# A change to a kernel

A Trainium2 kernel in raw Bass. Each change is traced through the code before it is run; then its result is given, and at the end why.

## The inputs

From the reference program:

~~~python
kernel_name = 'mk_gnn_preln_d2_gnn_r16_b16f2f'
~~~

The reference program's inputs, by name, type and shape:

~~~text
x: float32 [6250, 256]
src: int32 [100000]
dst: int32 [100000]
L0_gnn_W: float32 [3, 256, 256]
L0_gnn_b: float32 [3, 256]
L1_gnn_W1: float32 [256, 256]
L1_gnn_att_src1: float32 [1, 4, 64]
L1_gnn_att_dst1: float32 [1, 4, 64]
L1_gnn_b1: float32 [256]
L1_gnn_W2: float32 [256, 256]
L1_gnn_att_src2: float32 [1, 4, 64]
L1_gnn_att_dst2: float32 [1, 4, 64]
L1_gnn_b2: float32 [256]
~~~

## The kernel

This version passes the check below. Parts that the changes do not touch are left out, as marked.

~~~python
import concourse.bass as bass
from concourse import mybir
from contextlib import ExitStack
F32 = mybir.dt.float32
BF16 = mybir.dt.bfloat16
I32 = mybir.dt.int32
ALU = mybir.AluOpType
ACT = mybir.ActivationFunctionType
AX = mybir.AxisListType
P = 128
N = 6250
E = 100000
C = 256
# ... lines 14 to 17 left out
NT = -(-N // P)
NFULL = N // P
NREST = N - NFULL * P
EC = -(-E // P)
EPAD = EC * P - E
G = 16
GB = 4
NG = -(-(EC + NT - 1) // G)
NG += -NG % GB
S = NG * G
Q = G // 4
SB = -(-(S + 2 * G + 4) // P)
SX = SB * P
OUTSIDE = 50 * P
BIG = 1e30
EPS = 1e-5
SLOPE = 0.2
AW = C + 2 * H
TW = C + H
PW = C + 2 * H
RING = GB * G
U = 64
LAG = NT - 1
AHEAD = 3
OHR = 4
LW = 3 * 2 * H
TB = 7
# ... lines 45 to 55 stand in the diff
        def sb(name, shape, dt=F32):
            return ctx.enter_context(nc.sbuf_tensor(name, shape, dt))
        def sem(name):
            return ctx.enter_context(nc.semaphore(name))
        def dram(name, shape, dt=F32):
            return nc.dram_tensor(name, shape, dt, kind="Internal").ap()
        src_pad = dram("src_pad", (EC, P), I32)
        dst_pad = dram("dst_pad", (EC, P), I32)
        keys = dram("keys", (1, SX * P + 2))
        start_rows = dram("start_rows", (SX, P))
        end_rows = dram("end_rows", (SX, P))
        start_any = dram("start_any", (1, SX))
        end_any = dram("end_any", (1, SX))
        tile_of = dram("tile_of", (1, SX))
        chunk_of = dram("chunk_of", (1, SX), I32)
# ... lines 71 to 73 left out
        ring = sb("ring", [P, RING * AW])
        acc = sb("acc", [P, NT * AW])
        oh = sb("oh", [P, RING * P])
        dloc = sb("dloc", [P, SX])
        sidx = sb("sidx", [P, SX], I32)
        csrc = sb("csrc", [P, KB * P], I32)
        endt = sb("endt", [P, SX])
        tpk = sb("tpk", [1, SX // 4], I32)
        iota = sb("iota", [P, P])
        ident = sb("ident", [P, P])
        ones = sb("ones", [P, P])
        zrow = sb("zrow", [P, AW])
        onorm = sb("onorm", [P, NT])
# ... lines 87 to 89 left out
        bnst = sb("bnst", [P, 2 * 6])
# ... lines 91 to 94 left out
        bias = sb("bias", [P, C])
# ... lines 96 to 117 left out
        t1 = sb("t1", [P, H * G])
# ... lines 119 to 129 left out
        sm4 = sb("sm4", [1, 4 * H + 1])
# ... lines 131 to 134 left out
        main = [ctx.enter_context(nc.psum_tensor(f"main{i}", [P, 512], F32)) for i in range(4)]
        pso = [ctx.enter_context(nc.psum_tensor(f"pso{i}", [P, 512], F32)) for i in range(2)]
        psad = ctx.enter_context(nc.psum_tensor("psad", [P, 512], F32))
        psb = ctx.enter_context(nc.psum_tensor("psb", [P, 512], F32))
        ring3 = ring[:, :].rearrange("p (s w) -> p s w", w=AW)
        acc3 = acc[:, :].rearrange("p (t w) -> p t w", w=AW)
        xr = ring[:, 0:NT * C].rearrange("p (t c) -> p t c", c=C)
        xa = acc[:, 0:NT * C].rearrange("p (t c) -> p t c", c=C)
        x1_in = oh[:, 0:XB * TB * C].rearrange("p (b t c) -> p b t c", b=XB, c=C)
        stat3 = stat[:, :].rearrange("p (t k) -> p t k", k=2)
# ... lines 145 to 147 left out
        ad3 = ad[:, :].rearrange("p (b g k) -> p b g k", b=2, k=LW)
        def hg(ap):
            return ap.rearrange("p (h g) -> p h g", h=H)
        def logits_of(b):
# ... lines 152 to 213 stand in the diff
        def bc(ap, shape):
            return ap.to_broadcast(shape)
        edges_in = sem("edges_in")
        pads_set = sem("pads_set")
        pads_out = sem("pads_out")
        lin_in = sem("lin_in")
        x_in = sem("x_in")
        consts = sem("consts")
        pool_chain = sem("pool_chain")
        dve_chain = sem("dve_chain")
# ... lines 224 to 232 stand in the diff
        rowsT_done = sem("rowsT_done")
        rowsT_read = sem("rowsT_read")
        key_out = sem("key_out")
        key_edge = sem("key_edge")
        flags_ready = sem("flags_ready")
        flags_out = sem("flags_out")
        tiles_out = sem("tiles_out")
        tiles_in = sem("tiles_in")
        steps_ready = sem("steps_ready")
# ... lines 242 to 245 left out
        acc_clear = sem("acc_clear")
        table_stored = sem("table_stored")
        gathered = [sem(f"gathered{j}") for j in range(U)]
        arrived = sem("arrived")
        chunk_rows_in = sem("chunk_rows_in")
        chunk_rowsf = sem("chunk_rowsf")
        chunks_T = sem("chunks_T")
        chunks_T_read = sem("chunks_T_read")
        words_ready = sem("words_ready")
        words_in = sem("words_in")
# ... lines 256 to 298 left out
        ONES_COL = C
# ... lines 300 to 303 left out
        def oh_base(k):
            return k * (S + AHEAD)
        QT = (NG + 2) * Q + 2
        QL = QT + 1
        TURN_AT = (2, 6, 10, 13)
        LOGITS_AT = [max(j // 2, j - 3) for j in range(G)]
        def staged_rows(i, j, width, first=0):
# ... lines 311 to 362 stand in the diff
                             xa[:, q * TB:(q + 1) * TB, :]).then_inc(table_stored, 16)
            def store_stage(table, width, m, before):
                for i in range(0, NI):
                    sp.wait_ge(staged, 2 + m * NT + i * TB + TB)
                    sp.wait_ge(table_stored, 16 * NI * before + i * 16)
                    rows = oh[:, bass.ds((i & 1) * TB * AW, TB * AW)].rearrange("p (t w) -> p t w", w=AW)
                    sp.dma_start(rows_of(table, i, width), rows[:, :, 0:width]).then_inc(table_stored, 16)
            def landed(k, c):
                sp.wait_ge(gathered[c % U], 16 * (k * len(range(c % U, EC, U)) + c // U + 1))
                sp.sem_inc(arrived, 1)
            for k in range(HOPS):
# ... lines 374 to 377 left out
                sp.dma_start(bias[:, :], gb[k:k + 1, :].to_broadcast([P, C])).then_inc(w_in, 16)
# ... lines 379 to 382 left out
                else:
                    sp.wait_ge(added, 4 + HOPS * S)
                    for q in range(NI):
# ... lines 386 to 388 left out
                        if q == 0:
                            sp.dma_start(xr[0:NREST, NFULL, :], x[NFULL * P:N, :]).then_inc(rest_in, 16)
# ... lines 391 to 404 left out
            for l in range(LAYERS):
# ... lines 406 to 437 left out
                if l < LAYERS - 1:
                    for q in range(NI):
                        rows_back(q)
                        sp.wait_ge(back_in, 16 * (NI + l * NI + q + 1))
# ... lines 442 to 449 left out
            for q in range(NI):
# ... lines 451 to 456 left out
                sp.wait_ge(back_in, 16 * (LAYERS * NI + q + 1))
                sp.wait_ge(x1_back, 16 * (q + 1))
            for q in range(NI - XB, NI):
                store_result(q)
            sp.dma_start(out[NFULL * P:N, :], acc3[0:NREST, NFULL, 0:C]).then_inc(stored, 16)
            sp.wait_ge(stored, 16 * (2 * NI + 1))
            sp.wait_ge(table_stored, 16 * NI * (HOPS + LAYERS))
        @block.gpsimd
        def _(pool):
            chain = [0]
            def link(ins):
# ... lines 468 to 475 stand in the diff
                                         base=0, pattern=[[-1, P]], channel_multiplier=1))
            link(nc.gpsimd.memset(ones[:, :], 1.0))
            link(nc.gpsimd.memset(zt, 0.0))
# ... lines 479 to 503 stand in the diff
                    pool.nop(nofuse=True)
                    nc.gpsimd.tensor_copy(acc[:, bass.ds(i * AW, AW)], zrow[:, :]).then_inc(acc_clear, 1)
            def gather_conv(k):
                pool.wait_ge(table_stored, 16 * NI * (k + 1))
                for c in range(0, EC):
                    pool.wait_ge(products_done, CR + k * S + max(c - U + LAG + 1, 0))
                    pool.nop(nofuse=True)
                    pool.indirect_dma_start(ring3[:, c % U, 0:C], None, conv_tab[k],
                                            bass.IndirectOffsetOnAxis(ap=csrc[:, c:c + 1], axis=0)
                                            ).then_inc(gathered[c % U], 16)
            def gather_attn(l):
                pool.wait_ge(table_stored, 16 * NI * (HOPS + l + 1))
                for i in range(0, NG // GB):
                    for j in range(GB * G):
                        pool.wait_ge(products_done, CR + (HOPS + l) * S + i * GB * G + j + 1 - GB * G)
                        pool.nop(nofuse=True)
# ... lines 520 to 529 stand in the diff
                    pool.wait_ge(norm_in, 3)
                if k < HOPS - 1:
                    clear(k)
            pool.wait_ge(stored, 16 * NI)
            clear(HOPS)
            for l in range(LAYERS):
                gather_attn(l)
                pool.wait_ge(nself, l + 1)
                for i in range(0, NI):
                    pool.wait_ge(back_in, 16 * (NI + l * NI) + i * 16 + 16)
                    for j in range(TB):
                        r4 = ring[:, bass.ds((i * TB + j) * C, C)].rearrange("p (h c) -> p h c", h=H)
                        e4 = es[:, bass.ds((i * TB + j) * H, H)].rearrange("p (h o) -> p h o", o=1).to_broadcast([P, H, CH])
                        nc.gpsimd.tensor_tensor(r4, r4, e4, ALU.mult).then_inc(self_ready, 1)
# ... lines 544 to 546 left out
        def _(act):
            chain = [0]
            def link(ins):
                chain[0] += 1
                ins.then_inc(act_chain, 1)
# ... lines 552 to 562 stand in the diff
            root(rstd[:, :], 1)
            root(onorm[:, :], 2)
            act.wait_ge(norm_ready, 1)
# ... lines 566 to 571 stand in the diff
                                     ).then_inc(nb_ready, 1)
            for k in range(HOPS - 1):
                if k == 0:
                    root(inorm[:, :], 3)
                def tiles(i, last):
                    act.wait_ge(table_stored, i * 16 + (16 * (NI * (k + 1)) - 16))
                    for j in range(TB):
# ... lines 579 to 581 left out
                        nc.scalar.activation(staged_rows(i, j, C), tmp[:, (j % 2) * C:(j % 2 + 1) * C], ACT.Relu,
                                             scale=onorm[:, bass.ds(i * TB + j, 1)]).then_inc(staged, 1)
                act.wait_ge(added, 4 + (k + 1) * S)
# ... lines 585 to 589 left out
            act.wait_ge(added, 4 + HOPS * S)
# ... lines 591 to 595 left out
            def feed(m, ready, scaled):
                for i in range(0, NI):
                    for j in range(TB):
# ... lines 599 to 601 left out
                        to, a = nb[:, (j % 2) * C:(j % 2 + 1) * C], acc[:, bass.ds(t * AW, C)]
                        if scaled:
                            nc.scalar.activation(to, a, ACT.Relu, scale=rstd[:, bass.ds(t, 1)],
                                                 bias=nbias[:, bass.ds(t, 1)]).then_inc(nb_ready, 1)
# ... lines 606 to 608 left out
            for l in range(LAYERS):
# ... lines 610 to 618 left out
                def square_quad(col, at):
                    for k in range(4):
                        sq = nc.scalar.activation(oh[:, (at + k) * P:(at + k + 1) * P], iota[:, :], ACT.Square,
                                                  scale=-1.0, bias=dloc[:, col(k)])
# ... lines 623 to 674 left out
        def _(pe):
            pe.wait_ge(consts, 1)
            nc.tensor.matmul(psad[:, 0:NT], zero_b, zero_b[:, 0:NT], start=True, stop=False,
                             skip_group_check=True).then_inc(products_done, CR)
            nc.tensor.matmul(psb[:, 0:2], ident[:, :], ident[:, 0:2], start=True, stop=True).then_inc(hist_done, 2)
            nc.tensor.matmul(psb[:, 0:2], ident[:, :], ident[:, 0:2], start=True, stop=True).then_inc(rows_T, CR)
            nc.tensor.matmul(psb[:, 0:2], ident[:, :], ident[:, 0:2], start=True, stop=True).then_inc(logits_done, 2)
            nc.tensor.matmul(psb[:, 0:2], ident[:, :], ident[:, 0:2], start=True, stop=True).then_inc(projected, 2)
            def hist(first, end):
                for i in range(first, end):
# ... lines 685 to 713 stand in the diff
                    pe.nop(nofuse=True)
                for s in range(0, S):
                    if s % 8 == 0:
                        words = nc.values_load_multi_w_load_instructions(
                            cwords[0:1, s:s + 8], engines=[mybir.EngineType.PE], min_val=0, max_val=(1 << 25) - 1)[1]
                    pe.wait_ge(onehots, oh_base(k) + s + 1)
                    pe.wait_ge(added, k * S + s + 1)
                    pe.wait_ge(arrived, (words[s % 8] & 1023) + (k * EC + 1))
                    pe.nop(nofuse=True)
# ... lines 723 to 728 stand in the diff
                    pe.wait_ge(rows_T_copied, m * NT + i * TB + j + (2 if j == 0 else 1))
                    for b in range(2):
                        mm = nc.tensor.transpose(pso[j % 2][:, b * P:(b + 1) * P],
                                                 nb[:, (j % 2) * C + b * P:(j % 2) * C + (b + 1) * P], ident[:, :])
                    mm.then_inc(rows_T, 1)
                def multiply(i, j):
                    pe.wait_ge(rows_T_copied, m * NT + i * TB + j + 3)
                    pe.wait_ge(proj_read, m * NT + i * TB + j + (2 if j == 0 else 1))
                    for b in range(2):
                        mm = nc.tensor.matmul(main[j % 2][:, 0:width], aT[:, (j % 2) * C + b * P:(j % 2) * C + (b + 1) * P],
                                              weights[:, b * width:(b + 1) * width], start=b == 0, stop=b == 1)
                    mm.then_inc(projected, 1)
# ... lines 741 to 746 left out
            for k in range(HOPS):
                conv(k)
                pe.wait_ge(added, 4 + (k + 1) * S)
                pe.wait_ge(w_in, 32 * (k + 1))
                project(k, wc, C)
            for l in range(LAYERS):
# ... lines 753 to 755 left out
                def turn_quad(n, q):
                    pe.wait_ge(quads_ready, n + (l * QL + q + 1))
                    pe.wait_ge(ohT_copied, n + (l * QT + q + 1))
                    for k in range(4):
                        at = (4 * q + k) % RING
                        mm = nc.tensor.transpose(pso[q % 2][:, k * P:(k + 1) * P],
# ... lines 762 to 767 left out
                def logit_step(n, pk, j):
# ... lines 769 to 772 left out
                    mm = nc.tensor.matmul(psad[:, j * LW:(j + 1) * LW],
# ... lines 774 to 817 left out
                for it in range(0, NG // GB):
                    for b in range(GB):
# ... lines 820 to 822 left out
                        for k in range(G):
# ... lines 824 to 828 left out
                            nc.tensor.matmul(main[k % 4][:, 0:AW], oh[:, (b * G + k) * P:(b * G + k + 1) * P],
                                             ring3[:, b * G + k, :], start=True, stop=True).then_inc(products_done, 1)
# ... lines 831 to 846 left out
        def _(dve):
            chain = [0]
            def link(ins):
                chain[0] += 1
                ins.then_inc(dve_chain, 1)
                dve.wait_ge(dve_chain, chain[0])
            link(nc.vector.memset(sm4[:, :], 0.0))
# ... lines 854 to 857 left out
            nc.vector.memset(alpha[:, :], 0.0).then_inc(expo_ready, GB)
            dve.wait_ge(lin_in, 16)
            link(nc.vector.tensor_scalar(hi_i, lin, 7, None, ALU.arith_shift_right))
# ... lines 861 to 890 stand in the diff
            link(nc.vector.tensor_tensor(cum, pre, ce, ALU.add))
            link(nc.vector.tensor_tensor(cmpt, sid.rearrange("p (b o) -> p b o", o=1).to_broadcast([P, SB, NT]),
                                         cum.rearrange("p (o t) -> p o t", o=1).to_broadcast([P, SB, NT]), ALU.is_ge))
            link(nc.vector.tensor_reduce(ts, cmpt, AX.X, ALU.add))
            link(nc.vector.tensor_tensor(cmpo, cmpt, ov.rearrange("p (o t) -> p o t", o=1).to_broadcast([P, SB, NT]),
                                         ALU.mult))
            link(nc.vector.tensor_reduce(cs, cmpo, AX.X, ALU.add))
            link(nc.vector.tensor_tensor(cs, sid, cs, ALU.subtract))
            link(nc.vector.tensor_scalar(cs, cs, float(EC - 1), 0.0, ALU.min, ALU.max))
            link(nc.vector.tensor_scalar(tsc, ts, float(NT - 1), None, ALU.min))
            link(nc.vector.tensor_scalar(t128, ts, float(P), None, ALU.mult))
            nc.vector.tensor_copy(ci, cs).then_inc(chunks_ready, 1)
            dve.wait_ge(chunks_ready, 1)
            link(nc.vector.tensor_scalar(cslot, ci, U - 1, None, ALU.bitwise_and))
# ... lines 905 to 962 stand in the diff
            for k in (2, 1, 0):
# ... lines 964 to 975 stand in the diff
            def accumulate(t, k, width, s):
                dve.wait_ge(products_done, CR + s + 1)
                dve.wait_ge(added, 4 + s)
                a = acc[:, bass.ds(t * AW, width)]
                nc.vector.tensor_tensor(a, a, main[k][:, 0:width], ALU.add).then_inc(added, 1)
            def conv(k):
                dve.wait_ge(table_stored, 16 * NI * (k + 1))
                if k:
                    dve.wait_ge(onehots, oh_base(k))
                    dve.wait_ge(acc_clear, NT * (k + 1))
                for s in range(AHEAD):
                    onehot(slice(s, s + 1), s)
                for s in range(0, S):
                    if s % 4 == 0:
                        pk = dve.value_load(tpk[0:1, s // 4:s // 4 + 1], min_val=0, max_val=(1 << 24) - 1)
                    dve.wait_ge(products_done, CR + k * S + s)
# ... lines 992 to 997 stand in the diff
                    dve.wait_ge(projected, m * NT + i * TB + j + (2 if j == 0 else 1))
                    nc.vector.tensor_copy(aT[:, (j % 2) * C:(j % 2 + 1) * C], pso[j % 2][:, 0:C]
                                          ).then_inc(rows_T_copied, 1)
# ... lines 1001 to 1022 left out
            for k in range(HOPS):
                conv(k)
                dve.wait_ge(added, 4 + (k + 1) * S)
# ... lines 1026 to 1322 left out
~~~

## The check

Each version is built for the chip and then run in the instruction-level simulator with its race detector on. The run must end, and the outputs must be finite and agree with the reference within bounds. A version can fail by a data race, a semaphore race, a deadlock, NaN or inf, wrong values, a read of memory that it has not written, or a refusal by the build. The simulator fills memory that was never written with NaN and refuses most reads of bytes that still belong to an earlier tile. The race detector takes semaphore waits and drains, with what follows from them, as order. Queue order serves between TensorE's matmuls and transposes, except in the row-tile case below; on another engine it does not order a compute instruction's write after an earlier compute instruction's read, whatever the distance. It also counts as data races, when nothing orders them, two engines on one PSUM bank and 32-partition quadrant, reads included; two matmuls from different row tiles of one tiling mode into one bank and quadrant; and two Pool instructions in which different Q7 cores both read or both write the same 16 partitions, the cores being counted from each operand's start partition. A wait on an engine's compute instruction covers its earlier compute instructions. Most reads of SBUF or PSUM bytes last written under another tensor's name are refused, padding included.

## Change 1, to the kernel above

~~~diff
--- before.py
+++ after.py
@@ -45,11 +45,13 @@
 KB = 7
 NI = NT // TB
 XB = 4
-HB = 17
-NH = EC // (2 * HB)
+HB = 20
+LP = 125
+LC = E // LP
+NH = LC // (2 * HB)
 DVEC = 2 * CH
 CR = 32
-assert EC % (2 * HB) == 0 and NT % TB == 0 and S % 8 == 0 and U > LAG + 1 and S >= EC + NT - 1
+assert LP * LC == E and LC % (2 * HB) == 0 and NT % TB == 0 and S % 8 == 0 and U > LAG + 1 and S >= EC + NT - 1
 def gnn(nc, x, src, dst, gw, gb, w1, as1, ad1, b1, w2, as2, ad2, b2, out):
     ctx = ExitStack()
     with ctx:
@@ -152,62 +154,66 @@
             return (ad3[:, b % 2, :, 0:H].rearrange("p g h -> p h g"), ad3[:, b % 2, :, H:2 * H].rearrange("p g h -> p h g"))
         def slot(b):
             return ring3[:, b * G:(b + 1) * G, :]
-        lin = ring[:, 0:EC].bitcast(I32)
-        lo_i = ring[:, EC:2 * EC].bitcast(I32)
-        hi_i = ring[:, 2 * EC:3 * EC].bitcast(I32)
-        lo_b = ring[:, 3 * EC:3 * EC + EC // 2].bitcast(BF16)
-        hi_b = ring[:, 3 * EC + EC // 2:4 * EC].bitcast(BF16)
-        dlin = ring[:, 4 * EC:5 * EC].bitcast(I32)
-        dlin_f = ring[:, 5 * EC:6 * EC]
-        sgn = ring[:, 6 * EC:7 * EC]
-        o_lo, o_hi = 7 * EC, 7 * EC + HB * P
-        oh_lo = ring[:, o_lo:o_hi].bitcast(BF16).rearrange("p (b k n) -> p b k n", b=2, n=P)
-        oh_hi = ring[:, o_hi:o_hi + HB * NT].bitcast(BF16).rearrange("p (b k n) -> p b k n", b=2, n=NT)
+        lin = ring[:, 0:LC].bitcast(I32)
+        lo_i = ring[:, LC:2 * LC].bitcast(I32)
+        hi_i = ring[:, 2 * LC:3 * LC].bitcast(I32)
+        lo_b = ring[:, 3 * LC:3 * LC + LC // 2].bitcast(BF16)
+        hi_b = ring[:, 3 * LC + LC // 2:4 * LC].bitcast(BF16)
+        o_lo, o_hi = 4 * LC, 4 * LC + HB * P
+        oh_lo = ring[:, o_lo:o_hi].bitcast(BF16).rearrange("p (b n k) -> p b n k", b=2, k=HB)
+        oh_hi = ring[:, o_hi:o_hi + HB * NT].bitcast(BF16).rearrange("p (b n k) -> p b n k", b=2, k=HB)
         o_c = o_hi + HB * NT
-        iota_b = ring[:, o_c:o_c + P // 2].bitcast(BF16)
-        zero_b = ring[:, o_c + P // 2:o_c + P].bitcast(BF16)
-        o_c += P
+        iota_lo = ring[:, o_c:o_c + HB * P // 2].bitcast(BF16).rearrange("p (n k) -> p n k", k=HB)
+        o_c += HB * P // 2
+        iota_hi = ring[:, o_c:o_c + HB * NT // 2].bitcast(BF16).rearrange("p (n k) -> p n k", k=HB)
+        o_c += HB * NT // 2
+        zero_b = ring[:, o_c:o_c + P // 2].bitcast(BF16)
+        o_c += P // 2
+        drow_c = ring[:, o_c:o_c + KB * P].bitcast(I32).rearrange("p (b e) -> p b e", e=P)
+        o_c += KB * P
+        scrap = ring[:, o_c:o_c + C]
+        o_c += C
+        cmpf = ring[:, o_c:o_c + KB * NT]
+        cmpl = ring[:, o_c + KB * NT:o_c + 2 * KB * NT]
+        o_c += 2 * KB * NT
         thr = ring[:, o_c:o_c + NT]
-        cnt = ring[:, o_c + NT:o_c + 2 * NT]
-        bf = ring[:, o_c + 2 * NT:o_c + 3 * NT]
-        bi = ring[:, o_c + 3 * NT:o_c + 4 * NT].bitcast(I32)
-        fl = ring[:, o_c + 4 * NT:o_c + 5 * NT].bitcast(I32)
-        ce = ring[:, o_c + 5 * NT:o_c + 6 * NT].bitcast(I32)
-        ov = ring[:, o_c + 6 * NT:o_c + 7 * NT]
-        pre = ring[:, o_c + 7 * NT:o_c + 8 * NT]
-        cum = ring[:, o_c + 8 * NT:o_c + 9 * NT]
-        zt = ring[:, o_c + 9 * NT:o_c + 10 * NT]
-        o_c += 10 * NT
+        fl = ring[:, o_c + NT:o_c + 2 * NT]
+        ce = ring[:, o_c + 2 * NT:o_c + 3 * NT]
+        ov = ring[:, o_c + 3 * NT:o_c + 4 * NT]
+        pre = ring[:, o_c + 4 * NT:o_c + 5 * NT]
+        cum = ring[:, o_c + 5 * NT:o_c + 6 * NT]
+        zt = ring[:, o_c + 6 * NT:o_c + 7 * NT]
+        o_c += 7 * NT
         sid = ring[:, o_c:o_c + SB]
         ts = ring[:, o_c + SB:o_c + 2 * SB]
         cs = ring[:, o_c + 2 * SB:o_c + 3 * SB]
         ci = ring[:, o_c + 3 * SB:o_c + 4 * SB].bitcast(I32)
         tsc = ring[:, o_c + 4 * SB:o_c + 5 * SB]
-        t128 = ring[:, o_c + 5 * SB:o_c + 6 * SB]
-        sany = ring[:, o_c + 6 * SB:o_c + 7 * SB]
-        eany = ring[:, o_c + 7 * SB:o_c + 8 * SB]
-        cword = ring[:, o_c + 8 * SB:o_c + 9 * SB].bitcast(I32)
-        cslot = ring[:, o_c + 9 * SB:o_c + 10 * SB].bitcast(I32)
-        o_c += 2 * SB
+        cword = ring[:, o_c + 5 * SB:o_c + 6 * SB].bitcast(I32)
+        cslot = ring[:, o_c + 6 * SB:o_c + 7 * SB].bitcast(I32)
         padi = ring[0:1, o_c + 8 * SB:o_c + 8 * SB + P].bitcast(I32)
         strayf = ring[0:1, o_c + 8 * SB + P:o_c + 8 * SB + P + 2]
         o_c += 8 * SB + P + 2
         assert o_c <= RING * AW
-        srow = oh[:, 0:SX].bitcast(I32)
-        drow = oh[:, SX:2 * SX].bitcast(I32)
-        key = oh[:, 2 * SX:2 * SX + SB * (P + 2)].rearrange("p (b e) -> p b e", e=P + 2)
-        o_k = 2 * SX + SB * (P + 2)
+        o_k = OHR * P
+        srow = oh[:, o_k:o_k + SX].bitcast(I32)
+        drow = oh[:, o_k + SX:o_k + 2 * SX].bitcast(I32)
+        key = oh[:, o_k + 2 * SX:o_k + 2 * SX + SB * (P + 2)].rearrange("p (b e) -> p b e", e=P + 2)
+        o_k += 2 * SX + SB * (P + 2)
         srowf = oh[:, o_k:o_k + SX]
         dl = oh[:, o_k + SX:o_k + 2 * SX]
         sfr = oh[:, o_k + 2 * SX:o_k + 3 * SX]
-        assert o_k + 3 * SX <= RING * P
         efr = ohT_room[:, :]
         cmpt = dloc[:, 0:SB * NT].rearrange("p (b t) -> p b t", t=NT)
         cmpo = endt[:, 0:SB * NT].rearrange("p (b t) -> p b t", t=NT)
         trow = oh[0:1, o_k + 3 * SX:o_k + 4 * SX]
         tsum = oh[0:1, o_k + 4 * SX:o_k + 4 * SX + SX // 4]
         crowf = oh[:, o_k + 4 * SX + SX // 4:o_k + 4 * SX + SX // 4 + KB * P]
-        assert o_k + 4 * SX + SX // 4 + KB * P <= RING * P
+        o_k += 4 * SX + SX // 4 + KB * P
+        t128 = oh[:, o_k:o_k + SB]
+        sany = oh[:, o_k + SB:o_k + 2 * SB]
+        eany = oh[:, o_k + 2 * SB:o_k + 3 * SB]
+        assert o_k + 3 * SB <= RING * P
         KL = EC - (KB - 1) * P
         def b3(ap):
             return ap.rearrange("p (b e) -> p b e", e=P)
@@ -224,9 +230,13 @@
         act_chain = sem("act_chain")
         hist_onehots = sem("hist_onehots")
         hist_done = sem("hist_done")
-        dlin_ready = sem("dlin_ready")
+        dst_rows_in = sem("dst_rows_in")
+        ln_stats = sem("ln_stats")
+        hist_iotas = sem("hist_iotas")
+        keys_ready = sem("keys_ready")
         counts_ready = sem("counts_ready")
         counts_sum = sem("counts_sum")
+        counts_read = sem("counts_read")
         chunks_ready = sem("chunks_ready")
         rows_in = sem("rows_in")
         rowsf_ready = sem("rowsf_ready")
@@ -311,52 +321,45 @@
             return oh[:, bass.ds((i & 1) * TB * AW + (j * AW + first), width)]
         def rows_of(tab, i, width):
             return tab.rearrange("(t p) c -> p t c", p=P)[:, bass.ds(i * TB, TB), 0:width]
+        SROW_AT, EROW_AT = 64, 112
         block = ctx.enter_context(nc.Block())
         @block.sync
         def _(sp):
-            sp.dma_start(src_pad.rearrange("a b -> (a b)")[0:E].rearrange("(k f) -> k f", k=16),
-                         src.rearrange("(k f) -> k f", k=16)).then_inc(edges_in, 16)
-            sp.dma_start(dst_pad.rearrange("a b -> (a b)")[0:E].rearrange("(k f) -> k f", k=16),
-                         dst.rearrange("(k f) -> k f", k=16)).then_inc(edges_in, 16)
+            sp.wait_ge(pads_set, 1)
+            sp.dma_start(lin[0:LP, :], src.rearrange("(p f) -> p f", p=LP)).then_inc(lin_in, 16)
+            sp.wait_ge(pads_set, 3)
+            def chunk_rows(to, of, sem):
+                a, r = (KB - 1) * P, E // P
+                sp.dma_start(to[:, 0:KB - 1, :], of[0:a * P].rearrange("(b p e) -> p b e", p=P, e=P)).then_inc(sem, 16)
+                sp.dma_start(to[0:r - a, KB - 1, :], of[a * P:r * P].rearrange("(p e) -> p e", e=P)).then_inc(sem, 16)
+                sp.dma_start(to[r - a:r - a + 1, KB - 1, 0:E - r * P], of[r * P:E].rearrange("(p e) -> p e", p=1)
+                             ).then_inc(sem, 16)
+            chunk_rows(drow_c, dst, dst_rows_in)
             for q in range(7):
                 sp.dma_start(xa[:, q * TB:min((q + 1) * TB, NFULL), :],
                              x[q * TB * P:min((q + 1) * TB, NFULL) * P, :].rearrange("(t p) c -> p t c", p=P)
                              ).then_inc(x_in, 16)
-            sp.wait_ge(pads_set, 2)
+                if q == 1:
+                    sp.dma_start(src_pad.rearrange("a b -> (a b)")[0:E].rearrange("(k f) -> k f", k=16),
+                                 src.rearrange("(k f) -> k f", k=16)).then_inc(edges_in, 16)
+                    sp.dma_start(dst_pad.rearrange("a b -> (a b)")[0:E].rearrange("(k f) -> k f", k=16),
+                                 dst.rearrange("(k f) -> k f", k=16)).then_inc(edges_in, 16)
+            sp.wait_ge(pads_set, 6)
             sp.dma_start(xa[0:NREST, NFULL, :], x[NFULL * P:N, :]).then_inc(x_in, 16)
             sp.dma_start(src_pad[EC - 1:EC, P - EPAD:P], padi[0:1, 0:EPAD]).then_inc(pads_out, 16)
             sp.dma_start(dst_pad[EC - 1:EC, P - EPAD:P], padi[0:1, 0:EPAD]).then_inc(pads_out, 16)
             sp.dma_start(keys[0:1, 0:1], strayf[0:1, 0:1]).then_inc(pads_out, 16)
             sp.dma_start(keys[0:1, SX * P + 1:SX * P + 2], strayf[0:1, 1:2]).then_inc(pads_out, 16)
-            sp.wait_ge(edges_in, 32)
-            sp.wait_ge(pads_out, 64)
-            sp.dma_start(lin, src_pad.rearrange("a b -> (a b)").rearrange("(p f) -> p f", p=P)).then_inc(lin_in, 16)
-            sp.wait_ge(lin_in, 16)
-            sp.dma_start(dlin, dst_pad.rearrange("a b -> (a b)").rearrange("(p f) -> p f", p=P)).then_inc(lin_in, 16)
-            sp.dma_start(b3(csrc[:, 0:(KB - 1) * P]), src_pad[0:(KB - 1) * P, :].rearrange("(b p) e -> p b e", p=P)
-                         ).then_inc(chunk_rows_in, 16)
-            sp.dma_start(csrc[0:KL, (KB - 1) * P:KB * P], src_pad[(KB - 1) * P:EC, :]).then_inc(chunk_rows_in, 16)
-            sp.wait_ge(chunks_ready, 2)
-            sp.dma_start(keys[0:1, 1:1 + SX * P].rearrange("o (b p e) -> (o p) b e", p=P, e=P),
-                         key[:, :, 1:P + 1]).then_inc(key_out, 16)
+            chunk_rows(b3(csrc), src, chunk_rows_in)
             with nc.allow_non_contiguous_dma(reason="one element of each step"):
+                sp.wait_ge(chunks_ready, 1)
                 sp.dma_start(tile_of.rearrange("o (b p) -> (o p) b", p=P), tsc).then_inc(tiles_out, 16)
-                sp.wait_ge(key_out, 16)
-                kv = keys[0:1, 0:SX * P].rearrange("o (b p e) -> (o p) b e", p=P, e=P)
-                sp.dma_start(key[:, :, 0:1], kv[:, :, 0:1]).then_inc(key_edge, 16)
-                kn = keys[0:1, 2:SX * P + 2].rearrange("o (b p e) -> (o p) b e", p=P, e=P)
-                sp.dma_start(key[:, :, P + 1:P + 2], kn[:, :, P - 1:P]).then_inc(key_edge, 16)
+                sp.wait_ge(words_ready, 1)
+                sp.dma_start(chunk_of.rearrange("o (b p) -> (o p) b", p=P), cword).then_inc(words_in, 16)
                 sp.wait_ge(tiles_out, 16)
                 sp.dma_start(trow[0:1, :], tile_of).then_inc(tiles_in, 16)
-                sp.wait_ge(words_ready, 1)
-                sp.dma_start(chunk_of.rearrange("o (b p) -> (o p) b", p=P), cword).then_inc(words_in, 16)
                 sp.wait_ge(words_in, 16)
                 sp.dma_start(cwords[0:1, :], chunk_of).then_inc(words_in, 16)
-                sp.wait_ge(flags_ready, 1)
-                sp.dma_start(start_rows.rearrange("(b p) e -> p b e", p=P), b3(sfr)).then_inc(flags_out, 16)
-                sp.dma_start(end_rows.rearrange("(b p) e -> p b e", p=P), b3(efr)).then_inc(flags_out, 16)
-                sp.dma_start(start_any.rearrange("o (b p) -> (o p) b", p=P), sany).then_inc(flags_out, 16)
-                sp.dma_start(end_any.rearrange("o (b p) -> (o p) b", p=P), eany).then_inc(flags_out, 16)
             for q in range(NI):
                 sp.wait_ge(ln_rows, TB * (q + 1))
                 sp.dma_start(conv_tab[0].rearrange("(t p) c -> p t c", p=P)[:, q * TB:(q + 1) * TB, :],
@@ -468,8 +471,17 @@
                 chain[0] += 1
                 ins.then_inc(pool_chain, 1)
                 pool.wait_ge(pool_chain, chain[0])
+            nc.gpsimd.memset(lin[96:P, :], OUTSIDE).then_inc(pads_set, 1)
+            pool.wait_ge(pads_set, 1)
+            nc.gpsimd.memset(drow_c[:, KB - 1, :], OUTSIDE).then_inc(pads_set, 1)
+            pool.wait_ge(pads_set, 2)
+            nc.gpsimd.memset(csrc[:, (KB - 1) * P:KB * P], 0).then_inc(pads_set, 1)
+            link(nc.gpsimd.iota(iota_lo, pattern=[[1, P], [0, HB]], base=0, channel_multiplier=0,
+                                allow_small_or_imprecise_dtypes=True))
+            nc.gpsimd.iota(iota_hi, pattern=[[1, NT], [0, HB]], base=0, channel_multiplier=0,
+                           allow_small_or_imprecise_dtypes=True).then_inc(hist_iotas, 1)
             nc.gpsimd.memset(padi, OUTSIDE).then_inc(pads_set, 1)
-            link(nc.gpsimd.memset(strayf, -5.0))
+            nc.gpsimd.memset(strayf, -5.0).then_inc(pads_set, 1)
             nc.gpsimd.memset(xa[:, NFULL, :], 0.0).then_inc(pads_set, 1)
             link(nc.gpsimd.memset(ident[:, :], 0.0))
             link(nc.gpsimd.affine_select(out=ident[:, :], in_=ident[:, :], compare_op=ALU.not_equal, fill=1.0,
@@ -479,25 +491,19 @@
             link(nc.gpsimd.memset(zrow[:, :], 0.0))
             link(nc.gpsimd.iota(iota[:, :], pattern=[[1, P]], base=0, channel_multiplier=0,
                                 allow_small_or_imprecise_dtypes=True))
-            link(nc.gpsimd.iota(iota_b, pattern=[[1, P]], base=0, channel_multiplier=0,
-                                allow_small_or_imprecise_dtypes=True))
             link(nc.gpsimd.iota(thr, pattern=[[P, NT]], base=P, channel_multiplier=0,
                                 allow_small_or_imprecise_dtypes=True))
             link(nc.gpsimd.iota(sid, pattern=[[P, SB]], base=0, channel_multiplier=1,
                                 allow_small_or_imprecise_dtypes=True))
             nc.gpsimd.memset(zero_b, 0.0).then_inc(consts, 1)
             pool.wait_ge(chunks_ready, 1)
-            pool.wait_ge(lin_in, 32)
+            pool.wait_ge(edges_in, 32)
+            pool.wait_ge(pads_out, 64)
             for b in range(SB):
                 for row, tab in ((srow, src_pad), (drow, dst_pad)):
                     pool.indirect_dma_start(b3(row)[:, b, :], None, tab,
                                             bass.IndirectOffsetOnAxis(ap=ci[:, b:b + 1], axis=0)
                                             ).then_inc(rows_in, 16)
-            def clear_first():
-                pool.wait_ge(table_stored, 16 * NI)
-                for i in range(0, NT):
-                    pool.nop(nofuse=True)
-                    nc.gpsimd.tensor_copy(acc[:, bass.ds(i * AW, AW)], zrow[:, :]).then_inc(acc_clear, 1)
             def clear(m):
                 for i in range(0, NT):
                     pool.wait_ge(nb_ready, m * NT + i + 1)
@@ -520,10 +526,9 @@
                         pool.indirect_dma_start(ring3[:, j, 0:TW], None, attn_tab[l],
                                                 bass.IndirectOffsetOnAxis(ap=sidx[:, i * GB * G + j:i * GB * G + j + 1], axis=0)
                                                 ).then_inc(group_in[j // G], 16)
-            clear_first()
             pool.wait_ge(steps_ready, 1)
-            link(nc.gpsimd.memset(xr[:, NFULL, :], 0.0))
-            nc.gpsimd.memset(ring3[:, 0:U, ONES_COL:ONES_COL + 1], 1.0).then_inc(steps_ready, 1)
+            link(nc.gpsimd.memset(ring3[:, 0:U, ONES_COL:ONES_COL + 1], 1.0))
+            nc.gpsimd.memset(zrow[:, 0:1], 0.0).then_inc(steps_ready, 1)
             for k in range(HOPS):
                 gather_conv(k)
                 if k == 0:
@@ -552,11 +557,12 @@
                 act.wait_ge(act_chain, chain[0])
             act.wait_ge(consts, 1)
             nc.scalar.copy(t1[:, 1:2], ones[:, 0:1]).then_inc(staged, 2)
-            act.wait_ge(dlin_ready, 1)
+            act.wait_ge(x_in, 16 * 8)
             for t in range(NT):
-                link(nc.scalar.activation(sgn, dlin_f, ACT.Sign, scale=-1.0, bias=thr[:, t:t + 1],
-                                          accum_out=cnt[:, t:t + 1]))
-            nc.scalar.copy(t1[:, 0:1], cnt[:, 0:1]).then_inc(counts_ready, 1)
+                link(nc.scalar.activation(scrap, xa[:, t, :], ACT.Copy, scale=1.0 / C, accum_out=stat3[:, t, 0:1]))
+                link(nc.scalar.activation(scrap, xa[:, t, :], ACT.Square, scale=-1.0,
+                                          bias=stat3[:, t, 0:1], accum_out=stat3[:, t, 1:2]))
+            nc.scalar.copy(t1[:, 2:3], stat3[:, 0, 0:1]).then_inc(ln_stats, 1)
             def root(dst_, n):
                 act.wait_ge(norm_in, n)
                 nc.scalar.activation(dst_, dst_, ACT.Sqrt).then_inc(norm_sq, 1)
@@ -566,6 +572,21 @@
             for t in range(NT):
                 nc.scalar.activation(xa[:, t, :], xa[:, t, :], ACT.Relu, scale=rstd[:, t:t + 1],
                                      bias=nbias[:, t:t + 1]).then_inc(ln_rows, 1)
+            act.wait_ge(keys_ready, 1)
+            nc.scalar.dma_start(keys[0:1, 1:1 + SX * P].rearrange("o (b p e) -> (o p) b e", p=P, e=P),
+                                key[:, :, 1:P + 1]).then_inc(key_out, 16)
+            with nc.allow_non_contiguous_dma(reason="one element of each step"):
+                act.wait_ge(key_out, 16)
+                kv = keys[0:1, 0:SX * P].rearrange("o (b p e) -> (o p) b e", p=P, e=P)
+                nc.scalar.dma_start(key[:, :, 0:1], kv[:, :, 0:1]).then_inc(key_edge, 16)
+                kn = keys[0:1, 2:SX * P + 2].rearrange("o (b p e) -> (o p) b e", p=P, e=P)
+                nc.scalar.dma_start(key[:, :, P + 1:P + 2], kn[:, :, P - 1:P]).then_inc(key_edge, 16)
+                act.wait_ge(flags_ready, 1)
+                nc.scalar.dma_start(start_rows.rearrange("(b p) e -> p b e", p=P), b3(sfr)).then_inc(flags_out, 16)
+                nc.scalar.dma_start(end_rows.rearrange("(b p) e -> p b e", p=P), b3(efr)).then_inc(flags_out, 16)
+                nc.scalar.dma_start(start_any.rearrange("o (b p) -> (o p) b", p=P), sany).then_inc(flags_out, 16)
+                nc.scalar.dma_start(end_any.rearrange("o (b p) -> (o p) b", p=P), eany).then_inc(flags_out, 16)
+                act.wait_ge(flags_out, 64)
             def feed_sums(k, t, j):
                 act.wait_ge(rows_T, CR + k * NT + t + (0 if j == 0 else -1))
                 nc.scalar.activation(nb[:, (j % 2) * C:(j % 2 + 1) * C], acc[:, bass.ds(t * AW, C)], ACT.Copy
@@ -685,29 +706,36 @@
                     for b in range(2):
                         pe.wait_ge(hist_onehots, 2 * i + b + 1)
                         for j in range(HB):
-                            mm = nc.tensor.matmul(psad[:, 0:NT], oh_lo[:, b, j, :], oh_hi[:, b, j, :], start=False,
+                            mm = nc.tensor.matmul(psad[:, 0:NT], oh_lo[:, b, :, j], oh_hi[:, b, :, j], start=False,
                                                   stop=False, skip_group_check=True)
                         mm.then_inc(hist_done, 1)
-            hist(0, NH // 2)
+            hist(0, 2)
             pe.wait_ge(counts_ready, 1)
-            nc.tensor.matmul(main[0][:, 0:NT], ones[:, :], cnt, start=True, stop=True).then_inc(counts_sum, 1)
-            hist(NH // 2, NH)
+            nc.tensor.matmul(main[0][:, 0:KB * NT], ones[:, :], cmpf, start=True, stop=True)
+            nc.tensor.matmul(main[1][:, 0:KB * NT], ones[:, :], cmpl, start=True, stop=True).then_inc(counts_sum, 1)
+            hist(2, NH)
             nc.tensor.matmul(psad[:, 0:NT], zero_b, zero_b[:, 0:NT], start=False, stop=True,
                              skip_group_check=True).then_inc(hist_done, 1)
+            pe.wait_ge(counts_read, 1)
             pe.wait_ge(chunk_rowsf, 1)
             for b in range(KB):
                 if b >= 4:
                     pe.wait_ge(chunks_T_read, b - 3)
                 nc.tensor.transpose(main[b % 4][:, 0:P], b3(crowf)[:, b, :], ident[:, :]).then_inc(chunks_T, 1)
             pe.wait_ge(chunks_T_read, KB)
-            n = 0
-            for tabl, w in ((srowf, 1), (dl, 1), (efr, 2)):
-                pe.wait_ge(rowsf_ready, w)
-                for b in range(SB):
-                    if n >= 4:
-                        pe.wait_ge(rowsT_read, n - 3)
-                    nc.tensor.transpose(main[n % 4][:, 0:P], b3(tabl)[:, b, :], ident[:, :]).then_inc(rowsT_done, 1)
-                    n += 1
+            pe.wait_ge(rowsf_ready, 1)
+            for b in range(SB):
+                if b >= 4:
+                    pe.wait_ge(rowsT_read, b - 3)
+                nc.tensor.transpose(main[b % 4][:, 0:P], b3(dl)[:, b, :], ident[:, :]).then_inc(rowsT_done, 1)
+            pe.wait_ge(rowsT_read, SB)
+            def late_rows(s):
+                for table, w, first, n in ((srowf, 2, SROW_AT + 2, SB), (efr, 3, EROW_AT + 2, 2 * SB)):
+                    b = (s - first) // 4
+                    if 0 <= b < SB and (s - first) % 4 == 0:
+                        pe.wait_ge(rowsf_ready, w)
+                        pe.wait_ge(rowsT_read, n + b - 1)
+                        nc.tensor.transpose(pso[b % 2][:, 0:P], b3(table)[:, b, :], ident[:, :]).then_inc(rowsT_done, 1)
             def conv(k):
                 if k == 0:
                     pe.wait_ge(words_in, 32)
@@ -723,6 +751,8 @@
                     at = nc.s_assert_within(words[s % 8] >> 10, 0, (U - 1) * AW, skip_runtime_bounds_check_because="clamped on the chip before it is packed")
                     nc.tensor.matmul(main[s % 4][:, 0:C + 1], oh[:, (s % OHR) * P:(s % OHR + 1) * P],
                                      ring[:, bass.ds(at, C + 1)], start=True, stop=True).then_inc(products_done, 1)
+                    if k == 0:
+                        late_rows(s)
             def project(m, weights, width):
                 def turn(i, j):
                     pe.wait_ge(nb_ready, m * NT + i * TB + j + 1)
@@ -861,30 +891,33 @@
             link(nc.vector.tensor_scalar(lo_i, lin, P - 1, None, ALU.bitwise_and))
             link(nc.vector.tensor_copy(hi_b, hi_i))
             link(nc.vector.tensor_copy(lo_b, lo_i))
-            dve.wait_ge(consts, 1)
-            dve.wait_ge(lin_in, 32)
-            link(nc.vector.tensor_scalar(thr, thr, -0.5, None, ALU.add))
-            nc.vector.tensor_copy(dlin_f, dlin).then_inc(dlin_ready, 1)
+            dve.wait_ge(hist_iotas, 1)
             def hist(a, b):
                 for i in range(a, b):
                     for c in range(2):
                         dve.wait_ge(hist_done, 2 * i + c + 1)
-                        for to, of, n in ((oh_lo, lo_b, P), (oh_hi, hi_b, NT)):
+                        for to, of, of_iota, n in ((oh_lo, lo_b, iota_lo, P), (oh_hi, hi_b, iota_hi, NT)):
                             mm = nc.vector.tensor_tensor(
                                 to[:, c, :, :],
-                                of[:, bass.ds((2 * i + c) * HB, HB)].rearrange("p (k o) -> p k o", o=1)
-                                .to_broadcast([P, HB, n]),
-                                iota_b[:, 0:n].rearrange("p (o n) -> p o n", o=1).to_broadcast([P, HB, n]),
-                                ALU.is_equal)
+                                of[:, (2 * i + c) * HB:(2 * i + c + 1) * HB].rearrange("p (o k) -> p o k", o=1)
+                                .to_broadcast([P, n, HB]), of_iota, ALU.is_equal)
                         mm.then_inc(hist_onehots, 1)
-            hist(0, NH // 2)
+            hist(0, 2)
+            dve.wait_ge(consts, 1)
+            dve.wait_ge(dst_rows_in, 48)
+            thr_b = thr.rearrange("p (o t) -> p o t", o=1).to_broadcast([P, KB, NT])
+            for to, e in ((cmpf, 0), (cmpl, P - 1)):
+                mm = nc.vector.tensor_tensor(to.rearrange("p (b t) -> p b t", t=NT),
+                                             drow_c[:, :, e:e + 1].to_broadcast([P, KB, NT]), thr_b, ALU.is_lt)
+                if e == 0:
+                    link(mm)
+            mm.then_inc(counts_ready, 1)
+            hist(2, 3)
             dve.wait_ge(counts_sum, 1)
-            link(nc.vector.tensor_scalar(bf, main[0][:, 0:NT], float(EC * P), 0.5, ALU.add, ALU.mult))
-            link(nc.vector.tensor_scalar(bf, bf, float(E), None, ALU.min))
-            link(nc.vector.tensor_copy(bi, bf))
-            link(nc.vector.tensor_scalar(fl, bi, 7, None, ALU.arith_shift_right))
-            link(nc.vector.tensor_scalar(bi, bi, float(P - 1), None, ALU.add))
-            link(nc.vector.tensor_scalar(ce, bi, 7, None, ALU.arith_shift_right))
+            link(nc.vector.tensor_reduce(ce, main[0][:, 0:KB * NT].rearrange("p (b t) -> p t b", t=NT), AX.X, ALU.add))
+            nc.vector.tensor_reduce(fl, main[1][:, 0:KB * NT].rearrange("p (b t) -> p t b", t=NT), AX.X, ALU.add
+                                    ).then_inc(counts_read, 1)
+            dve.wait_ge(counts_read, 1)
             link(nc.vector.tensor_tensor(ov, ce, fl, ALU.subtract))
             link(nc.vector.tensor_tensor_scan(out=pre, data0=zt, data1=ov, initial=0.0, op0=ALU.add, op1=ALU.add))
             link(nc.vector.tensor_tensor(pre, pre, ov, ALU.subtract))
@@ -905,58 +938,36 @@
             link(nc.vector.tensor_scalar(cslot, cslot, float(AW), None, ALU.mult))
             link(nc.vector.tensor_scalar(cslot, cslot, 10, None, ALU.logical_shift_left))
             nc.vector.tensor_tensor(cword, cslot, ci, ALU.bitwise_or).then_inc(words_ready, 1)
-            link(nc.vector.memset(crowf, 0.0))
-            dve.wait_ge(chunk_rows_in, 32)
-            link(nc.vector.tensor_scalar(crowf[:, 0:(KB - 1) * P], csrc[:, 0:(KB - 1) * P], float(N - 1), None, ALU.min))
-            nc.vector.tensor_scalar(crowf[0:KL, (KB - 1) * P:KB * P], csrc[0:KL, (KB - 1) * P:KB * P], float(N - 1), None,
-                                    ALU.min).then_inc(chunk_rowsf, 1)
-            hist(NH // 2, NH)
-            dve.wait_ge(rows_in, 16 * 2 * SB)
-            tb = t128.rearrange("p (b o) -> p b o", o=1).to_broadcast([P, SB, P])
-            link(nc.vector.tensor_tensor(b3(dl), b3(drow), tb, ALU.subtract))
-            link(nc.vector.tensor_scalar(dl, dl, -1.0, float(P), ALU.max, ALU.min))
-            link(nc.vector.tensor_tensor(key[:, :, 1:P + 1], b3(dl), tb, ALU.add))
-            nc.vector.tensor_tensor(key[:, :, 1:P + 1], key[:, :, 1:P + 1], tb, ALU.add).then_inc(chunks_ready, 1)
-            nc.vector.tensor_scalar(srowf, srow, float(N - 1), None, ALU.min).then_inc(rowsf_ready, 1)
-            dve.wait_ge(hist_done, 2 * NH + 3)
-            link(nc.vector.tensor_scalar(onorm[:, :], psad[:, 0:NT], 1.0, None, ALU.max))
-            dve.wait_ge(x_in, 16 * 8)
-            for t in range(NT):
-                link(nc.vector.bn_stats(bnst[:, 0:6], xa[:, t, :]))
-                link(nc.vector.bn_aggr(stat3[:, t, :], bnst[:, 0:6]))
+            hist(3, NH - 4)
             def row_scales(n, m):
                 nc.vector.tensor_scalar(rstd[:, :], stat3[:, :, 1], EPS, None, ALU.add).then_inc(norm_in, 1)
                 dve.wait_ge(norm_sq, n)
                 link(nc.vector.reciprocal(rstd[:, :], rstd[:, :]))
                 link(nc.vector.tensor_tensor(nbias[:, :], stat3[:, :, 0], rstd[:, :], ALU.mult))
                 return nc.vector.tensor_scalar(nbias[:, :], nbias[:, :], -1.0, None, ALU.mult)
+            dve.wait_ge(ln_stats, 1)
+            link(nc.vector.tensor_scalar(stat3[:, :, 1], stat3[:, :, 1], 1.0 / C, None, ALU.mult))
             link(row_scales(1, 1))
+            hist(NH - 4, NH)
+            dve.wait_ge(hist_done, 2 * NH + 3)
+            link(nc.vector.tensor_scalar(onorm[:, :], psad[:, 0:NT], 1.0, None, ALU.max))
             nc.vector.tensor_copy(onorm[:, :], onorm[:, :]).then_inc(norm_in, 1)
             dve.wait_ge(norm_sq, 2)
             link(nc.vector.reciprocal(onorm[:, :], onorm[:, :]))
             link(nc.vector.tensor_tensor(rstd[:, :], rstd[:, :], onorm[:, :], ALU.mult))
             nc.vector.tensor_tensor(nbias[:, :], nbias[:, :], onorm[:, :], ALU.mult).then_inc(norm_ready, 1)
-            dve.wait_ge(key_edge, 32)
-            link(nc.vector.tensor_tensor(b3(sfr), key[:, :, 1:P + 1], key[:, :, 0:P], ALU.not_equal))
-            link(nc.vector.tensor_scalar(sfr, sfr, -BIG, None, ALU.mult))
-            nc.vector.tensor_tensor(b3(efr), key[:, :, 1:P + 1], key[:, :, 2:P + 2], ALU.not_equal
-                                    ).then_inc(rowsf_ready, 1)
+            dve.wait_ge(chunk_rows_in, 48)
+            nc.vector.tensor_scalar(crowf, csrc[:, :], float(N - 1), None, ALU.min).then_inc(chunk_rowsf, 1)
+            dve.wait_ge(rows_in, 16 * 2 * SB)
+            tb = t128.rearrange("p (b o) -> p b o", o=1).to_broadcast([P, SB, P])
+            link(nc.vector.tensor_tensor(b3(dl), b3(drow), tb, ALU.subtract))
+            nc.vector.tensor_scalar(dl, dl, -1.0, float(P), ALU.max, ALU.min).then_inc(rowsf_ready, 1)
             for b in range(KB):
                 dve.wait_ge(chunks_T, b + 1)
                 nc.vector.tensor_copy(csrc[:, b * P:(b + 1) * P], main[b % 4][:, 0:P]).then_inc(chunks_T_read, 1)
-            for n in range(2 * SB):
-                dve.wait_ge(rowsT_done, n + 1)
-                to = sidx if n < SB else dloc
-                b = n % SB
-                nc.vector.tensor_copy(to[:, b * P:(b + 1) * P], main[n % 4][:, 0:P]).then_inc(rowsT_read, 1)
-            for n in range(2 * SB, 3 * SB):
-                dve.wait_ge(rowsT_done, n + 1)
-                b = n % SB
-                nc.vector.tensor_copy(endt[:, b * P:(b + 1) * P], main[n % 4][:, 0:P]).then_inc(rowsT_read, 1)
-            link(nc.vector.tensor_scalar(efr, efr, -BIG, None, ALU.mult))
-            link(nc.vector.tensor_reduce(sany, b3(sfr), AX.X, ALU.min))
-            nc.vector.tensor_reduce(eany, b3(efr), AX.X, ALU.min).then_inc(flags_ready, 1)
-            dve.wait_ge(rowsT_read, 3 * SB)
+            for b in range(SB):
+                dve.wait_ge(rowsT_done, b + 1)
+                nc.vector.tensor_copy(dloc[:, b * P:(b + 1) * P], main[b % 4][:, 0:P]).then_inc(rowsT_read, 1)
             dve.wait_ge(tiles_in, 16)
             tq = trow[0:1, :].rearrange("p (q k) -> p q k", k=4)
             link(nc.vector.tensor_copy(tsum[0:1, :], tq[:, :, 3]))
@@ -964,12 +975,43 @@
                 link(nc.vector.scalar_tensor_tensor(out=tsum[0:1, :], in0=tsum[0:1, :], scalar=64.0, in1=tq[:, :, k],
                                                     op0=ALU.mult, op1=ALU.add))
             link(nc.vector.tensor_copy(tpk[0:1, :], tsum[0:1, :]))
-            dve.wait_ge(flags_out, 64)
             dve.wait_ge(words_in, 32)
             dve.wait_ge(chunks_T_read, KB)
+            dve.wait_ge(rowsT_read, SB)
             nc.vector.memset(sm4[:, :], 0.0).then_inc(steps_ready, 1)
+            dve.wait_ge(table_stored, 16 * NI)
+            for q in range(NI):
+                link(nc.vector.memset(acc[:, q * TB * AW:(q + 1) * TB * AW], 0.0))
+            nc.vector.memset(sm4[:, :], 0.0).then_inc(acc_clear, NT)
+            dve.wait_ge(acc_clear, NT)
             dve.wait_ge(steps_ready, 2)
-            dve.wait_ge(acc_clear, NT)
+            def flag_work(s):
+                if s == SROW_AT - 16:
+                    link(nc.vector.tensor_tensor(key[:, :, 1:P + 1], b3(dl), tb, ALU.add))
+                if s == SROW_AT - 12:
+                    nc.vector.tensor_tensor(key[:, :, 1:P + 1], key[:, :, 1:P + 1], tb, ALU.add).then_inc(keys_ready, 1)
+                if s == SROW_AT - 8:
+                    nc.vector.tensor_scalar(srowf, srow, float(N - 1), None, ALU.min).then_inc(rowsf_ready, 1)
+                if s == EROW_AT - 16:
+                    dve.wait_ge(key_edge, 32)
+                    link(nc.vector.tensor_tensor(b3(sfr), key[:, :, 1:P + 1], key[:, :, 0:P], ALU.not_equal))
+                if s == EROW_AT - 12:
+                    link(nc.vector.tensor_scalar(sfr, sfr, -BIG, None, ALU.mult))
+                if s == EROW_AT - 8:
+                    nc.vector.tensor_tensor(b3(efr), key[:, :, 1:P + 1], key[:, :, 2:P + 2], ALU.not_equal
+                                            ).then_inc(rowsf_ready, 1)
+                for to, first, n in ((sidx, SROW_AT + 4, SB), (endt, EROW_AT + 4, 2 * SB)):
+                    b = (s - first) // 4
+                    if 0 <= b < SB and (s - first) % 4 == 0:
+                        dve.wait_ge(rowsT_done, n + b + 1)
+                        nc.vector.tensor_copy(to[:, b * P:(b + 1) * P], pso[b % 2][:, 0:P]).then_inc(rowsT_read, 1)
+                if s == EROW_AT + 36:
+                    dve.wait_ge(rowsT_read, 3 * SB)
+                    link(nc.vector.tensor_scalar(efr, efr, -BIG, None, ALU.mult))
+                if s == EROW_AT + 40:
+                    link(nc.vector.tensor_reduce(sany, b3(sfr), AX.X, ALU.min))
+                if s == EROW_AT + 44:
+                    nc.vector.tensor_reduce(eany, b3(efr), AX.X, ALU.min).then_inc(flags_ready, 1)
             def onehot(col, at):
                 return nc.vector.tensor_scalar(oh[:, at * P:(at + 1) * P], iota[:, :], dloc[:, col], None,
                                                ALU.is_equal).then_inc(onehots, 1)
@@ -992,6 +1034,8 @@
                     onehot(bass.ds(s + AHEAD, 1), (s + AHEAD) % OHR)
                     t = tile_number((pk >> (6 * (s % 4))) & 63)
                     accumulate(t, s % 4, C + 1, k * S + s)
+                    if k == 0:
+                        flag_work(s)
             def project(m, epilogue, prepare=None):
                 def copy_out(i, j):
                     dve.wait_ge(rows_T, CR + m * NT + i * TB + j + 1)
~~~

### Trace

1. Hunks in diff order.
- Constants: HB 17→20, LP=125, LC=800, NH=800/40=20.
- `ring`/`oh` views re-laid. New: iota_lo, iota_hi, drow_c, scrap, cmpf, cmpl. t128, sany, eany move to `oh`.
- Semaphores: dst_rows_in, ln_stats, hist_iotas, keys_ready, counts_read added; dlin_ready gone.
- SP: src read directly, chunk rows by `chunk_rows`, key and flag DMAs removed.
- Pool: pad memsets and expanded iotas added; `clear_first` and the `xr[:, NFULL, :]` memset removed.
- ACT: LN statistics replace Sign counts; key and flag DMAs added.
- PE: strided histogram, main[0]/main[1] counts, late transposes into pso.
- DVE: comparisons, acc memset, `flag_work`.

2. Sizes. EC=782, NT=49, NFULL=48, NREST=106, NG=52, S=832, SB=7, SX=896. Ring: oh_lo 3200, oh_hi 5760, iota_lo 6740, iota_hi 8020, zero_b 8510, drow_c 8574, scrap 9470, cmpf 9726, thr 10412, sid 10755, end 10941. `ring` holds 64*AW columns, at least 16384. Oh: o_k=512, then 2304, 3214, 7918, end 7939 ≤ 8192. Both asserts hold. Slots 0:512 (OHR=4) stay clear of the views still live in conv(0).

3. Edge loading. `lin[96:P]` is set to 6400 and SP waits pads_set 1 before filling 0:125. Rows 125..127 give hi=50, which matches no value below 49. The memset starts at partition 96, so its Q7 cores differ from the next full memset's; `pool.wait_ge(pads_set, 1)` separates them. chunk_rows moves 768 chunks, then 13 rows, then row 13 with 32 elements. The rest of block 6 is preset, and pads_set 3 covers it for both tables.

4. Counts. Chunks whose first dst is below 128(t+1) number ceil(count/128); those whose last is below number floor(count/128). At t=48 the threshold 6272 gives 782 and 781, since the preset 6400 fails the comparison. The outputs are 343 columns, inside one bank. cmpf is linked and cmpl raises counts_ready. PE waits counts_read before reusing main.

5. Could the histogram deadlock? PE starts hist_done at 2. DVE hist(0,2) waits 1..4; PE consumes four blocks, reaching 6. DVE hist(2,3) waits 5 and 6, then counts_sum, which PE posts before hist(2,NH). The final value is 2+40+1=43=2NH+3. No cycle.

6. LN statistics. ACT waits x_in 128, from eight DMAs. Each activation is linked, so mean as bias is ordered, as is scrap reuse. DVE divides the square sum by C after ln_stats. Tile 48 pad rows are zeroed in xa before the pads_set 6 wait, so they are finite.

7. Could ring views be overwritten by gathers too soon? Gathers follow steps_ready 1. DVE posts that after rows_in, tiles_in, words_in 32, chunks_T_read and hist_done 43, covering ci, tsc, cword and zero_b. t128, still read at s=48 and s=52, now lies in `oh`. Closed by those waits.

8. Late rows. srowf transposes run at PE s=66..90, DVE copies at 68..92. b=2 at s=74 waits rowsT_read 8, the b=0 read. b=6 waits 12. For efr, b=0 at s=114 waits only 13, while the last srow read of pso[0] is number 14. Is it a race? PE also waits rowsf_ready 3, raised by DVE at s=104, after the s=92 copy; that wait covers it. efr is scaled at s=148 after rowsT_read 21.

9. Key path. DVE raises keys_ready at s=52; ACT writes keys, waits key_out 16, reads edges; DVE waits key_edge 32 at s=96. ACT needs nothing from later conv steps before key_edge. The stray edges are covered through pads_out→Pool→rows_in→DVE→keys_ready. ACT waits flags_out 64 before staging over `oh`. flags_ready comes at s=156, so the printed lines show no cycle.

10. acc clearing. DVE waits `table_stored, 16 * NI`, clears seven strips covering 49*AW, adds NT and waits it. Pool's later clear(0) makes 2*NT for k=1. Same-engine reads of acc are ordered by acc_clear.

11. Removed Pool memset: `link(nc.gpsimd.memset(xr[:, NFULL, :], 0.0))`. xr tile 48 is ring columns 12288..12543. Setup ends at 10941, so no setup view writes there. Gathers write `ring3[:, c % U, 0:C]` and the ones memset writes only column C. The slot width is C+2H, so these leave columns C+1..C+2H-1 unwritten. With H=4, slot 46 starts at 12144 and its gap is 12401..12407, inside tile 48. H=2 puts the gap at 12477..12479 and H=1 at 12383, also inside.

12. Does a load fill the gap? The last hop loads `xr[0:NREST, NFULL, :]`, only partitions 0..105. Partitions 106..127 keep gathered values in most columns and never-written bytes in the gap. Before the change those gap bytes held 0.0. No printed line of the new version writes them before `gather_attn`.

13. Who reads them? The residual epilogue is in the left-out lines, so the partition range is not printed. The printed tile operations on acc and xa use all 128 partitions (`xa[:, t, :]`, `acc[:, bass.ds(t * AW, width)]`), and only final DMAs cut to NREST. If the residual add takes all 128, it reads never-written bytes; on a chip, a NaN among them could enter acc pad rows and the projected table. An attention matmul over nodes would then multiply one-hot zeros by NaN.

14. Weighing. The waits in steps 3 to 10 close. What remains is step 11: the write is gone, the bytes lie inside a tile loaded on 106 rows only, and harm depends on an unprinted full-partition read that the zeroing appears to have served. Such a read would meet never-written bytes on every schedule. The forecast is a read of unwritten ring bytes after the last hop, held with moderate confidence. If the epilogue is limited to NREST, the version passes, and the riskiest access would then be the pso[0] reuse closed by rowsf_ready 3.

Verdict before the run: it reads memory that it has not written, or goes out of bounds (chance of passing: 45 in 100).

### Result

The version read memory that it had not written, or went out of bounds.

~~~text
RuntimeError: Attempt to read data for sbuf tensor ring (id: 6) accessed memory that's partially uninitialized
~~~

## Trying a fix

Steps 11 to 13 found it: `ring` is the tensor named, and "partially" fits the columns between two gathered slots inside `xr[:, NFULL, :]`, unwritten on partitions 106 to 127. The full-partition reader is likely in left-out lines. The repair must write that tile before the ones and the gathers.

~~~diff
--- before.py
+++ after.py
@@ -528,4 +528,5 @@
                                                 ).then_inc(group_in[j // G], 16)
             pool.wait_ge(steps_ready, 1)
+            link(nc.gpsimd.memset(xr[:, NFULL, :], 0.0))
             link(nc.gpsimd.memset(ring3[:, 0:U, ONES_COL:ONES_COL + 1], 1.0))
             nc.gpsimd.memset(zrow[:, 0:1], 0.0).then_inc(steps_ready, 1)
~~~

The restored memset gives the gap columns a value on all 128 partitions. It follows `steps_ready` 1, lies above the setup views that end at 10941, and its `link` puts it before the ones column that it overlaps and before every gather. No semaphore count changes, because `link` counts for itself. The remaining risk is a second fault in the late flag work or the left-out lines, which the early stop may have hidden. Chance of passing: 87 in 100.

The patched version passed the check.

The run confirms that this single memset clears the message, and no second fault shows in the simulator; the patched version was not run on a chip. It does not show which instruction read the tile; the try marked its reader as likely in left-out lines. The patch cures the fault, and every other part of the change stays. It gives up only the removal of one Pool memset.

## Why change 1 failed

The deciding rule is the check's: bytes must be written before they are read, on each partition of the read. Before the change, the Pool memset of tile 48 kept it, since the later gathers only put finite values over part of that tile. On a chip the gap would hold leftover bytes in node rows that the output omits. Whether they reach real rows through a later matmul is not printed, so harm is unclear (not run).

The trace in hindsight. The forecast was right, and steps 11 and 12 decided it and hold. The recount gives 10941 for the end of the ring views, 7939 for `oh`, 43 for the last `hist_done`, and 12401..12407, 12477..12479 and 12383 for the gaps. Step 13 rested on left-out lines: the result settles that something reads unwritten `ring` bytes, but not which instruction, nor the projected-table route to NaN. Its clause that only final DMAs cut to `NREST` is false: the early load into `xa[0:NREST, NFULL, :]` and the later load into `xr[0:NREST, NFULL, :]` cut to it too. The forecast does not turn on that clause. The pass of the patched version also settles, for the simulator only, the doubts of steps 5, 8 and 9 about the histogram order, the `pso` reuse and the key path.

To carry over. When a change removes a memset on an aliased buffer, list every remaining writer that comes before each read, by column and partition, including slot padding that gathers skip and the partitions that a partial last-tile load leaves out.
